# A change to a kernel

A Trainium2 kernel in raw Bass. Each change is traced through the code before it is run; then its result is given, and at the end why.

## The inputs

The reference program's inputs, by name, type and shape:

~~~text
L0_attn_x: float32 [2, 1024, 128]
L0_attn_Wq: float32 [128, 128]
L0_attn_bq: float32 [128]
L0_attn_Wk: float32 [128, 1024]
L0_attn_bk: float32 [1024]
L0_attn_Wv: float32 [128, 1024]
L0_attn_bv: float32 [1024]
L0_attn_Wo: float32 [1024, 128]
L0_attn_bo: float32 [128]
L0_attn_Wc: float32 [8, 64]
L0_ffn_group_centroids: float32 [8, 128]
L0_ffn_expert_centroids: float32 [32, 128]
L0_ffn_bias: float32 [32]
L0_ffn_wg: float32 [32, 128, 256]
L0_ffn_wu: float32 [32, 128, 256]
L0_ffn_wd: float32 [32, 256, 128]
L0_ffn_sg: float32 [128, 256]
L0_ffn_su: float32 [128, 256]
L0_ffn_sd: float32 [256, 128]
~~~

## The kernel

This version passes the check below. Parts that the changes do not touch are left out, as marked.

~~~python
from contextlib import ExitStack
import concourse.bass as bass
from concourse import mybir
F32 = mybir.dt.float32
F32R = mybir.dt.float32r
BF16 = mybir.dt.bfloat16
U32 = mybir.dt.uint32
I32 = mybir.dt.int32
ALU = mybir.AluOpType
ACT = mybir.ActivationFunctionType
AX = mybir.AxisListType
P = 128
B, T, D = 2, 1024, 128
NT = B * T // P
HT = T // P
E, G, K = 32, 8, 4
EG = E // G
KG = G // 2
HID = 256
HC = HID // P
CAP = int(B * T / E * K * 1.25)
PAIR = 2 * CAP
PT = PAIR // P
NPAIR = E // 2
SLOTS = E * CAP
SKIP = 2 * SLOTS
DX = D + 8
X_TOK, X_EXP = D, D + 1
RES = K * B * T
LAYER = 2 * RES
NH, LAT, HD = 16, 64, 8
HG = 4
NG = NH // HG
RW = 32
R0 = 2
VW = LAT + 1
SCALE = 1.0 / 8.0
NEG = -1.0e30
C_ID, C_TRI, C_CS, C_CT, C_I8, C_I32 = 0, 128, 256, 384, 512, 520
C_SQ, C_LQ, C_SK, C_LK, C_S2, C_L2, C_EPS, C_ONE = 552, 553, 554, 555, 556, 557, 558, 560
C_TOK, C_EID, C_K, C_N = 688, 704, 709, 713
ROWS = [(i, c, min(512, (i + 1) * P) if c == 0 else (i - 3) * P) for i in range(HT) for c in range(1 + i // 4)]
NS = 2 * len(ROWS)
CHUNKS = [(j, j * P, 512 - j * P, 0) for j in range(4)] + \
         [(j, max(512, j * P), 1024 - max(512, j * P), 1) for j in range(8)]
NC = len(CHUNKS)
SLOT = HG * NC
AT_QK, AT_SPLIT, AT_LN, AT_TR, AT_SC, AT_READ, AT_CNT, AT_S0 = 0, 2, 3, 10, 14, 16, 16, 18
AT_MAX, AT_MT, AT_QC = AT_S0 + NS, AT_S0 + NS + 2, AT_S0 + NS + 3
G_COMB, G_LN1, G_LN0, G_ROUTE = 0, 1, NG, NG + 1
def score_bank(f):
    return 2 if f == 2 else 6
def program(nc, x, Wq, bq, WkT, bk, Wv, bv, Wo, bo, WcT, gcen, ecen, ebias, wg, wu, wd, sg, su, sd, consts, out):
    xbuf = nc.dram_tensor("xbuf", [SLOTS, DX], F32).ap()
    ybuf = nc.dram_tensor("ybuf", [RES, D], F32).ap()
    x_t = x.rearrange("b (n p) d -> p (b n) d", p=P)
    out_t = out.rearrange("b (n p) d -> p (b n) d", p=P)
    with ExitStack() as ctx:
        def sb(name, shape, dt=F32):
            return ctx.enter_context(nc.sbuf_tensor(name, shape, dt))
        def sem(name):
            return ctx.enter_context(nc.semaphore(name))
        PS = ctx.enter_context(nc.psum_tensor("PS", [P, 8, 512], F32))
        def flat(b0, n):
            return PS[:, b0:b0 + n, :].rearrange("p b n -> p (b n)")
# ... lines 66 to 71 left out
        xs = sb("xs", [P, NT, D])
# ... lines 73 to 104 left out
        gate = sb("gate", [P, 2, HT * K])
# ... lines 106 to 113 left out
        yg = sb("yg", [P, HT, K, D])
# ... lines 115 to 137 left out
        M = sb("M", [P, HT, HG, RW])
# ... lines 139 to 141 left out
        area_v = sb("area_v", [P, HT * NH * VW + P - VW])
        def parts(area, first, *shapes):
            views, at = [], first
            for shape, pattern, sizes in shapes:
                v = area[:, at:at + shape]
                views.append(v.rearrange(pattern, **sizes) if pattern else v)
                at += shape
            assert at <= area.shape[1]
            return views
# ... lines 151 to 166 left out
        wgt, wut, wdt, xe = [wgt0, wgt1], [wut0, wut1], [wdt0, wdt1], [xe0, xe1]
        oh, pc, geq = parts(yg[:].rearrange("p t k d -> p (t k d)"), 0, *[(HT * K * E, "p (n e) -> p n e", dict(e=E))] * 2,
                            (HT * KG * G, "p (n e) -> p n e", dict(e=G)))
        yT = parts(area_v, 0, (T, None, None), (T, None, None))
        s_const = sem("s_const")
        s_x = sem("s_x")
        s_cen = sem("s_cen")
        s_w = sem("s_w")
        s_zero = sem("s_zero")
        s_fill = sem("s_fill")
        s_filly = sem("s_filly")
        s_cst = sem("s_cst")
        s_dve = sem("s_dve")
        s_act = sem("s_act")
        s_cn = sem("s_cn")
# ... lines 182 to 189 left out
        xnT_ps = sem("xnT_ps")
        xnT_ready = sem("xnT_ready")
        nrm_ready = sem("nrm_ready")
        sc_ready = sem("sc_ready")
# ... lines 194 to 197 left out
        cum_ready = sem("cum_ready")
        slot_ready = sem("slot_ready")
        scat = sem("scat")
        sh_gu = sem("sh_gu")
# ... lines 202 to 216 left out
        y_out = [sem(f"y_out{j}") for j in range(2)]
        gath = [sem(f"gath{t}") for t in range(HT)]
        comb = sem("comb")
        v_ps = sem("v_ps")
        v_a = sem("v_a")
# ... lines 222 to 243 left out
        N_W = 13 * 16
        @block.sync
        def _(sp):
            sp.dma_start(cst[:], consts).then_inc(s_const, 16)
            for h in range(4):
                sp.dma_start(xs[:, 4 * h:4 * h + 4, :], x_t[:, 4 * h:4 * h + 4, :]).then_inc(s_x, 16)
            sp.dma_start(cen[0:G, :], gcen).then_inc(s_cen, 16)
            sp.dma_start(cen[G:G + E, :], ecen).then_inc(s_cen, 16)
# ... lines 252 to 256 left out
            for k in range(4):
                sp.dma_start(xb_flat[:, k * zrow:(k + 1) * zrow], zt[:, 0:zrow]).then_inc(s_fill, 16)
            sp.dma_start(sgw[:], sg).then_inc(s_w, 16)
            sp.dma_start(suw[:], su).then_inc(s_w, 16)
            sp.dma_start(sdw[:], sd.rearrange("(c p) d -> p c d", p=P)).then_inc(s_w, 16)
            sp.dma_start(wkT, WkT).then_inc(s_w, 16)
            sp.dma_start(wq_in[:].rearrange("p h d -> p (h d)"), Wq).then_inc(s_w, 16)
            sp.dma_start(wv_in[:], Wv).then_inc(s_w, 16)
            sp.dma_start(wo_in[:], Wo.rearrange("(c p) d -> p c d", p=P)).then_inc(s_w, 16)
            for a in range(2):
                sp.dma_start(wcT[a * LAT:(a + 1) * LAT, a, :], WcT).then_inc(s_w, 16)
            sp.dma_start(bq2[:].rearrange("a h d -> a (h d)"), bq).then_inc(s_w, 16)
            sp.dma_start(bk2[:], bk).then_inc(s_w, 16)
            sp.dma_start(bvc[:], bv).then_inc(s_w, 16)
            sp.dma_start(bor[:], bo.rearrange("(a n) -> a n", a=1)).then_inc(s_w, 16)
            yb_flat = ybuf.rearrange("(p c) d -> p (c d)", p=P)
            for k in range(2):
                sp.dma_start(yb_flat[:, k * HG * T:(k + 1) * HG * T], zt).then_inc(s_filly, 16)
            def pair_in(L, n, j):
                if L or not isinstance(n, int) or n >= 2:
                    sp.wait_ge(y_sb, n * 2 + 2 * NPAIR * L)
                sp.dma_start(wgt[j], wg[bass.ds(n * 2, 2)].rearrange("e p h -> p e h")).then_inc(w_in[j], 16)
                sp.dma_start(wut[j], wu[bass.ds(n * 2, 2)].rearrange("e p h -> p e h")).then_inc(w_in[j], 16)
                for a in range(2):
                    sp.dma_start(wdt[j][:, a], wd[bass.ds(n * 2 + a, 1)].rearrange("e (c p) d -> p (e c) d", p=P))\
                        .then_inc(w_in[j], 16)
                sp.wait_ge(scat, 64 * 16 * (L + 1))
                sp.dma_start(xe[j], xbuf[bass.ds(n * PAIR, PAIR)].rearrange("(c p) d -> p c d", p=P)).then_inc(x_in[j], 16)
            def expert_pairs(L):
                for j in range(2):
                    pair_in(L, j, j)
                with sp.Fori(0, NPAIR // 2 - 1) as it:
                    for j in range(2):
                        pair_in(L, it * 2 + (j + 2), j)
            def results(L, H, t):
                if t == 0:
                    for j in range(2):
                        sp.wait_ge(y_out[j], 16 * PT * NPAIR // 2 * (L + 1))
                if 2 * L + H > 0:
                    sp.wait_ge(comb, (2 * L + H - 1) * HT + t + 1)
                tile = H * HT + t
                sp.dma_start(yg[:, t], ybuf[tile * P * K:(tile + 1) * P * K].rearrange("(p k) d -> p k d", k=K))\
                    .then_inc(gath[t], 16)
            expert_pairs(0)
            for t in range(HT):
# ... lines 302 to 315 left out
            for t in range(NT):
                if t < HT:
                    results(1, 1, t)
                sp.wait_ge(comb, NT + t + 1)
                sp.dma_start(out_t[:, t, :], xs[:, t, :]).then_inc(s_out, 16)
            sp.wait_ge(s_out, 16 * NT)
        @block.gpsimd
        def _(pool):
            for k in range(2):
                nc.gpsimd.memset(Kz[k][:].rearrange("p h t -> p (h t)").bitcast(F32), 0.0).then_inc(s_zero, 1)
            def scatter(L, H, lo, hi):
                pool.wait_ge(slot_ready, 2 * L + H + 1)
                pool.wait_ge(s_fill, 16 * 4)
                for t in range(lo, hi):
                    for k in range(K):
                        pool.indirect_dma_start(
                            xbuf[:, :], bass.IndirectOffsetOnAxis(ap=sidx[:, H, t * K + k:t * K + k + 1], axis=0),
                            xn[:, H * HT + t, :], None, bounds_check=SLOTS - 1, oob_is_err=False).then_inc(scat, 16)
            def results(L):
                pool.wait_ge(s_filly, 32)
                if L:
                    pool.wait_ge(comb, NT)
                with pool.Fori(0, NPAIR // 2) as it:
                    for j in range(2):
                        pool.wait_ge(y_sb, it * 4 + (2 * NPAIR * L + 2 * j + 4))
                        pool.sem_inc(y_begun, 1)
                        for t in range(PT):
                            pool.indirect_dma_start(
                                ybuf[:, :], bass.IndirectOffsetOnAxis(ap=yidx[:, j, t:t + 1], axis=0),
                                yo[j][:, t, :], None, bounds_check=RES - 1, oob_is_err=False).then_inc(y_out[j], 16)
# ... lines 346 to 352 left out
        def _(act):
# ... lines 354 to 357 left out
            nc.scalar.activation(csq[:, 1:2], csq[:, 0:1], ACT.Sqrt).then_inc(s_cn, 1)
            def ln_std_dev(r):
                act.wait_ge(ln_stat, r + 1)
                nc.scalar.activation(std[:], mv[:, :, 1], ACT.Sqrt, bias=cst[:, C_EPS:C_EPS + 1]).then_inc(ln_std, 1)
            def ln_scaled(r, H, norms):
                for q in range(2):
                    act.wait_ge(xnT_ps, 2 * r + q + 1)
                    nc.scalar.activation(xnT[:, H * T + 512 * q:H * T + 512 * q + 512], PS[:, q, :], ACT.Copy)\
                        .then_inc(xnT_ready, 1)
                if norms:
                    for t in range(HT):
                        act.wait_ge(xn_ready, HT * r + t + 1)
                        ins = nc.scalar.activation(sqj[:], xn[:, H * HT + t, 0:D], ACT.Square,
                                                   accum_out=ssq[:, t:t + 1])
                        ins.then_inc(s_act, 1)
                        n_act[0] += 1
                        act.wait_ge(s_act, n_act[0])
                    nc.scalar.activation(nrm[:, H, :], ssq[:], ACT.Sqrt).then_inc(nrm_ready, 1)
            n_act = [1]
            def gates(f):
                act.wait_ge(gd_ready, f + 1)
                nc.scalar.activation(ge[:, f % 2], gd[:, f % 2], ACT.Exp).then_inc(ge_ready, 1)
            def shared(L):
                for q in range(4):
                    for c in range(HC):
                        n = 8 * L + 2 * q + c
                        act.wait_ge(sh_gu, n + 1)
                        if n >= 4:
                            act.wait_ge(sh_h, n - 3)
                        nc.scalar.activation(sil[q % 2][:, c, :], PS[:, 2 + c, :], ACT.Silu).then_inc(sh_sil, 1)
            def experts(L):
                with act.Fori(0, NPAIR // 2) as it:
                    for j in range(2):
                        act.wait_ge(xeT_ps, it * 2 + (NPAIR * L + j + 1))
                        nc.scalar.activation(xeT[j][:], flat(0, 2)[:, 0:PAIR], ACT.Copy).then_inc(xeT_sb, 1)
                        for a in range(2):
                            for c in range(HC):
                                act.wait_ge(gu_ready, it * 8 + (4 * NPAIR * L + 4 * j + 2 * a + c + 1))
                                act.wait_ge(h_ready, it * 8 + (4 * NPAIR * L + 4 * j + 2 * a + c + 1))
                                nc.scalar.activation(sil[a][:, c, 0:CAP], PS[:, 2 + c, 0:CAP], ACT.Silu)\
                                    .then_inc(sil_ready, 1)
            def qk_round(Gi):
                for q, col in ((0, C_SQ), (1, C_SK)):
                    act.wait_ge(qk_ps, 2 * Gi + q + 1)
                    if Gi and q == 0:
                        act.wait_ge(qc_ready, Gi)
                    if Gi and q == 1:
                        act.wait_ge(kz_ready, 16 * HG * Gi)
                    nc.scalar.activation((Qn, Kn)[q][:], flat(2 * q, 2), ACT.Identity,
                                         scale=cst[:, col:col + 1]).then_inc(tq_ready, 1)
            def values(b):
                if b:
                    act.wait_ge(wo_ps, HT)
                for j in range(HT):
                    act.wait_ge(v_ps, HT * b + j + 1)
                    nc.scalar.activation(vs[:, j, 0:8, 0:LAT], PS[:, 2 * (j % 2), :].rearrange("p (h l) -> p h l", l=LAT),
                                         ACT.Copy).then_inc(v_a, 1)
            def heads(Gi):
                for n in range(SLOT):
                    N = SLOT * Gi + n
                    if n == AT_QK + 1 and Gi + 1 < B * NG:
                        qk_round(Gi + 1)
                    if n == AT_TR + 1 and Gi == G_LN1:
                        ln_scaled(3, 1, False)
                    if n == AT_TR + 1 and Gi == G_LN0:
                        ln_scaled(4, 0, True)
                    if n == AT_LN + 1 and Gi in (G_LN1, G_LN0):
                        ln_std_dev({G_LN1: 3, G_LN0: 4}[Gi])
                    if n == AT_S0 and Gi == G_ROUTE:
                        gates(2)
                    w = CHUNKS[n % NC][2]
                    act.wait_ge(st_ready, N + 1)
                    if N >= 4:
                        act.wait_ge(pv_done, N - 3)
                    nc.scalar.activation(pT[:, N % 4, 0:w], PS[:, 4 + N % 2, 0:w], ACT.Exp).then_inc(exp_done, 1)
            def out_rows(b):
                for i in range(HT):
                    n = HT * b + i
                    act.wait_ge(yt_ps, n + 1)
                    if n >= 2:
                        act.wait_ge(wo_ps, n - 1)
                    nc.scalar.activation(yT[i % 2][:, 0:512], PS[:, 2 * (i % 2), :], ACT.Copy).then_inc(yt_a, 1)
            for r, H, norms in ((0, 0, True), (1, 1, True)):
                ln_std_dev(r)
                ln_scaled(r, H, norms)
            gates(0)
            gates(1)
            shared(0)
            experts(0)
            ln_std_dev(2)
            ln_scaled(2, 0, False)
            for b in range(B):
                values(b)
                if b == 0:
                    qk_round(0)
                for g in range(NG):
                    heads(NG * b + g)
                out_rows(b)
            ln_std_dev(5)
            ln_scaled(5, 1, True)
            gates(3)
            shared(1)
            experts(1)
        @block.vector
        def _(dve):
            n_dve = [0]
            def link(ins):
                n_dve[0] += 1
                ins.then_inc(s_dve, 1)
                dve.wait_ge(s_dve, n_dve[0])
            tt, ts, stt = nc.vector.tensor_tensor, nc.vector.tensor_scalar, nc.vector.scalar_tensor_tensor
            nc.vector.memset(wcT[:], 0.0).then_inc(s_zero, 1)
            nc.vector.memset(M[:], 0.0)
            nc.vector.memset(mxp[:], -3.0e38)
            nc.vector.memset(wqx[:], 0.0)
            nc.vector.memset(wkx[:], 0.0)
            nc.vector.memset(bqf[:], 0.0)
            link(nc.vector.memset(bkf[:], 0.0))
            nc.vector.memset(bkf[:, :, 0:R0], 1.0)
            nc.vector.memset(ones2[:].bitcast(F32), 1.0)
            nc.vector.memset(xn[:, :, D:DX], 0.0)
            nc.vector.memset(st[:], 0.0)
            nc.vector.memset(mv[:], 0.0).then_inc(h_ready, 2)
            nc.vector.memset(rn[:], 0.0).then_inc(y_sb, 2)
            nc.vector.memset(rec[:], 0.0).then_inc(y_ps, 2)
            nc.vector.memset(gsum[:], 0.0)
            nc.vector.memset(mxm[:], 0.0)
            dve.wait_ge(s_const, 16)
            nc.vector.tensor_copy(identb[:], ident)
# ... lines 487 to 493 left out
            link(nc.vector.reciprocal(csq[:, 3:4], csq[:, 2:3]))
            ts(cenn[:], cen[:], csq[:, 3:4], None, ALU.mult).then_inc(s_cnn, 1)
            dve.wait_ge(s_ct, 1)
            nc.vector.tensor_copy(cenT[:], PS[:, 6, 0:G + E]).then_inc(s_ctc, 1)
            def fold():
                dve.wait_ge(s_w, N_W)
                dve.wait_ge(s_wk, 1)
                for r in range(3):
                    c = slice(R0 + HD * r, R0 + HD * r + HD)
                    ts(wqx[:, :, c], wq_in[:], SCALE, None, ALU.mult)
                    ts(bqf[:, :, c], bq2[:], SCALE, None, ALU.mult)
                    nc.vector.tensor_copy(wkx[:, :, c], PS[:, 6, 0:P].rearrange("p (h d) -> p h d", d=HD))
                    link(nc.vector.tensor_copy(bkf[:, :, c], PS[0:2, 7, 0:P].rearrange("p (h d) -> p h d", d=HD)))
                nc.vector.tensor_copy(brow[:], PS[0:1, 7, P:2 * P])
                for src, dst in ((bqf, bqx), (bkf, bkx)):
                    f = src[:].rearrange("p h r -> p (h r)")
                    link(ts(bqs[:].bitcast(F32R), f, cst[0:2, C_S2:C_S2 + 1], None, ALU.mult))
                    link(stt(dst[:], f, cst[0:2, C_L2:C_L2 + 1], bqs[:], ALU.mult, ALU.add))
                nc.vector.memset(rstd[:], 0.0).then_inc(s_ax, 1)
            def ln(r, H):
                t0 = H * HT
                for t in range(HT):
                    ins = nc.vector.bn_stats(st[:, t, :], xs[:, t0 + t, :])
                link(ins)
                for t in range(HT):
                    ins = nc.vector.bn_aggr(mv[:, t, :], st[:, t, :])
                ins.then_inc(ln_stat, 1)
                dve.wait_ge(ln_std, r + 1)
                link(nc.vector.reciprocal(rstd[:], std[:]))
                if r >= 2:
                    dve.wait_ge(scat, 64 * 16)
                for t in range(HT):
                    ts(xn[:, t0 + t, 0:D], xs[:, t0 + t, :], mv[:, t, 0:1], rstd[:, t:t + 1], ALU.subtract, ALU.mult)\
                        .then_inc(xn_ready, 1)
            def route_scores(f, H):
                bank = score_bank(f)
                dve.wait_ge(nrm_ready, f + 1)
                link(ts(rn[:], nrm[:, H, :], 1e-12, None, ALU.max))
                link(nc.vector.reciprocal(rn[:], rn[:]))
                dve.wait_ge(sc_ready, f + 1)
                sc = PS[:, bank, 0:HT * (G + E)].rearrange("p (t n) -> p t n", n=G + E)
                link(tt(gs[:], sc[:, :, 0:G], rn[:].unsqueeze(2).broadcast_to([P, HT, G]), ALU.mult))
                tt(es[:], sc[:, :, G:G + E], rn[:].unsqueeze(2).broadcast_to([P, HT, E]), ALU.mult).then_inc(sc_read, 1)
            def route_choice(f, H):
                dve.wait_ge(sc_read, f + 1)
                link(tt(es[:], es[:], ebb[:].unsqueeze(1).broadcast_to([P, HT, E]), ALU.add))
                for t in range(HT):
                    ins = nc.vector.max(v8[:, t, :], gs[:, t, :])
# ... lines 542 to 546 left out
                link(tt(geq[:], cst[:, C_I8:C_I8 + G].unsqueeze(1).broadcast_to([P, HT * KG, G]),
                        idf[:].rearrange("p t k -> p (t k)").unsqueeze(2).broadcast_to([P, HT * KG, G]), ALU.is_equal))
                link(nc.vector.tensor_reduce(gm[:], geq[:].rearrange("p (t k) g -> p t g k", k=KG), AX.X, ALU.add))
                ts(pen[:], gm[:], 1.0e9, -1.0e9, ALU.mult, ALU.add)
                gmf = gm[:].rearrange("p t g -> p (t g)").unsqueeze(2).broadcast_to([P, HT * G, EG])
                pnf = pen[:].rearrange("p t g -> p (t g)").unsqueeze(2).broadcast_to([P, HT * G, EG])
                mkf = mk[:].rearrange("p t (g e) -> p (t g) e", e=EG)
                link(tt(mkf, es[:].rearrange("p t (g e) -> p (t g) e", e=EG), gmf, ALU.mult))
                link(tt(mkf, mkf, pnf, ALU.add))
                for t in range(HT):
                    ins = nc.vector.max(v8[:, t, :], mk[:, t, :])
# ... lines 558 to 565 left out
                with nc.allow_low_precision("zeros and ones"):
                    nc.vector.tensor_reduce(sel[:, H * HT:H * HT + HT, :], oh[:].rearrange("p (t k) e -> p t e k", k=K),
                                            AX.X, ALU.add).then_inc(sel_ready, 1)
            def route_slots(f, H):
                dve.wait_ge(ge_ready, f + 1)
                link(nc.vector.tensor_reduce(gsum[:], ge[:, H], AX.X, ALU.add))
                link(nc.vector.reciprocal(gsum[:], gsum[:]))
                tt(ge[:, H], ge[:, H], gsum[:].unsqueeze(2).broadcast_to([P, HT, K]), ALU.mult)
                dve.wait_ge(cum_ready, f + 1)
                cnt = PS[:, score_bank(f) + 1, H * HT * E:(H + 1) * HT * E].rearrange("p (t e) -> p t e", e=E)
                link(tt(pc[:].rearrange("p (t k) e -> p t k e", k=K), oh[:].rearrange("p (t k) e -> p t k e", k=K),
                        cnt.unsqueeze(2).broadcast_to([P, HT, K, E]), ALU.mult))
                link(nc.vector.tensor_reduce(pos[:], pc[:], AX.X, ALU.add))
                ts(over[:], pos[:], float(CAP), float(SKIP), ALU.is_gt, ALU.mult)
                ts(keep[:], pos[:], float(CAP), 0.5, ALU.is_le, ALU.mult)
                link(stt(slf[:], eif[:].rearrange("p t k -> p (t k)"), float(CAP), pos[:], ALU.mult, ALU.add))
                nc.vector.tensor_copy(xn[:, H * HT:H * HT + HT, X_EXP:X_EXP + K], eif[:])
                ts(xn[:, H * HT:H * HT + HT, X_TOK], cst[:, C_TOK + H * HT:C_TOK + H * HT + HT],
                   float(LAYER * (f // 2)), None, ALU.add)
                link(tt(gate[:, H, :], ge[:, H].rearrange("p t k -> p (t k)"), keep[:], ALU.mult))
                stt(sidx[:, H, :], slf[:], -1.0, over[:], ALU.add, ALU.add).then_inc(slot_ready, 1)
            def shared(L):
                for q in range(4):
                    for c in range(HC):
                        n = 8 * L + 2 * q + c
                        dve.wait_ge(sh_sil, n + 1)
                        if n >= 4:
                            dve.wait_ge(sh_y, (n - 4) // 2 + 1)
                        tt(hb[q % 2][:, c, :], sil[q % 2][:, c, :], PS[:, 4 + c, :], ALU.mult).then_inc(sh_h, 1)
                    if q:
                        shared_x(L, q - 1)
                shared_x(L, 3)
            def shared_x(L, q):
                dve.wait_ge(sh_y, 4 * L + q + 1)
                xq = xs[:, 4 * q:4 * q + 4, :].rearrange("p t d -> p (t d)")
                stt(xq, PS[:, 6 + q % 2, :], 0.5, xq, ALU.mult, ALU.add).then_inc(sh_x, 1)
            def result_rows(L, it, j):
                def step(i):
                    return it * 8 + (4 * NPAIR * L + 4 * j + i)
                dve.wait_ge(x_in[j], it * 16 + (16 * NPAIR // 2 * L + 16))
                tt(hit[:], xe[j][:, :, X_EXP:X_EXP + K], eid[:].unsqueeze(2).broadcast_to([P, PT, K]), ALU.is_equal)\
                    .then_inc(idx_step, 1)
                dve.wait_ge(idx_step, step(1))
                ts(eid[:], eid[:], 2.0, None, ALU.add)
                tt(hit[:], hit[:], cst[:, C_K:C_K + K].unsqueeze(1).broadcast_to([P, PT, K]), ALU.mult).then_inc(idx_step, 1)
                dve.wait_ge(idx_step, step(2))
                nc.vector.tensor_reduce(kth[:], hit[:], AX.X, ALU.add).then_inc(idx_step, 1)
                dve.wait_ge(idx_step, step(3))
                if L or not isinstance(it, int) or it:
                    dve.wait_ge(y_out[j], it * (16 * PT) + 16 * PT * NPAIR // 2 * L)
                stt(yidx[:, j, :], kth[:], float(LAYER * (L + 1)), xe[j][:, :, X_TOK], ALU.add, ALU.subtract)\
                    .then_inc(idx_step, 1)
                dve.wait_ge(idx_step, step(4))
            def experts(L):
                link(nc.vector.tensor_copy(eid[:], cst[:, C_EID:C_EID + PT]))
                two_pairs(L, 0)
                with dve.Fori(0, NPAIR // 2 - 1) as it:
                    two_pairs(L, it + 1)
            def two_pairs(L, it):
                for j in range(2):
                    for a in range(2):
                        for c in range(HC):
                            dve.wait_ge(sil_ready, it * 8 + (4 * NPAIR * L + 4 * j + 2 * a + c + 1))
                            if c == 0:
                                dve.wait_ge(y_ps, it * 4 + (2 * NPAIR * L + 2 * j + a) + 1)
                            tt(hb[a][:, c, 0:CAP], sil[a][:, c, 0:CAP], PS[:, 4 + c, 0:CAP], ALU.mult)\
                                .then_inc(h_ready, 1)
                    result_rows(L, it, j)
                    for a in range(2):
                        dve.wait_ge(y_ps, it * 4 + (2 * NPAIR * L + 2 * j + a + 3))
                        ya = PS[:, 6 + a, 0:3 * D].rearrange("p (t d) -> p t d", d=D)
                        if a == 0:
                            nc.vector.tensor_copy(yo[j][:, 0:2, :], ya[:, 0:2, :])
                            nc.vector.tensor_copy(yo[j][0:64, 2, :], ya[0:64, 2, :]).then_inc(y_sb, 1)
                        else:
                            nc.vector.tensor_copy(yo[j][64:P, 2, :], ya[64:P, 0, :])
                            nc.vector.tensor_copy(yo[j][:, 3:5, :], ya[:, 1:3, :]).then_inc(y_sb, 1)
            def combine(L, H):
                for t in range(HT):
                    dve.wait_ge(gath[t], 16 * (2 * L + H + 1))
                    xt = xs[:, H * HT + t, :]
                    for k in range(K):
                        ins = stt(xt, yg[:, t, k, :], gate[:, H, t * K + k:t * K + k + 1], xt, ALU.mult, ALU.add)
                        if k < K - 1:
                            link(ins)
                    ins.then_inc(comb, 1)
                dve.wait_ge(comb, HT * (2 * L + H + 1))
            def qk_parts(Gi):
                for q, (dst, col) in enumerate(((Qn, C_LQ), (Kn, C_LK))):
                    dve.wait_ge(tq_ready, 2 * Gi + q + 1)
                    stt(dst[:], flat(2 * q, 2), cst[:, col:col + 1], dst[:].bitcast(F32), ALU.mult, ALU.add)\
                        .then_inc(qk_split, 1)
            def row_max(Gi, s):
                i, c, w = ROWS[s // 2]
                hp = s % 2
                dve.wait_ge(s_ready, NS * Gi + s + 1)
                nc.vector.tensor_reduce(mxp[:, i, c, 2 * hp:2 * hp + 2], PS[:, 2 * hp:2 * hp + 2, 0:w], AX.X, ALU.max)\
                    .then_inc(smax, 1)
            def max_parts(Gi):
                dve.wait_ge(smax, NS * Gi + NS)
                link(tt(mxm[:], mxp[:, :, 0, :], mxp[:, :, 1, :], ALU.max))
                if Gi:
                    dve.wait_ge(mt_ready, Gi)
                link(ts(M[:, :, :, 0].bitcast(F32R), mxm[:], -1.0, None, ALU.mult))
                stt(M[:, :, :, 1].bitcast(F32R), mxm[:], -1.0, M[:, :, :, 0], ALU.mult, ALU.subtract)\
                    .then_inc(m_ready, 1)
            def q_with_max(Gi):
                dve.wait_ge(mt_ready, Gi + 1)
                tt(Qc[Gi % 2][:], flat(0, 2), Qn[:].bitcast(F32), ALU.add).then_inc(qc_ready, 1)
            def normalise(Gi, hh, half):
                X = HG * Gi + hh
                dve.wait_ge(pv_done, SLOT * Gi + NC * hh + (4 if half == 0 else NC))
                o = PS[:, 6 + half, :].rearrange("p (t l) -> p t l", l=P)
                link(nc.vector.reciprocal(rec[:, half], o[:, :, LAT:VW]))
                h = (Gi % NG) * HG + hh
                tt(os_[:, 4 * half:4 * half + 4, h * LAT:(h + 1) * LAT], o[:, :, 0:LAT],
                   rec[:, half].broadcast_to([P, 4, LAT]), ALU.mult).then_inc(norm_done, 1)
            def values(b):
                if b:
                    dve.wait_ge(wo_ps, HT)
                nc.vector.memset(area_v[:, HT * NH * VW:], 0.0)
                nc.vector.memset(vs[:, :, :, LAT:VW], 1.0)
                for j in range(HT):
                    dve.wait_ge(v_ps, HT * b + j + 1)
                    nc.vector.tensor_copy(vs[:, j, 8:16, 0:LAT],
                                          PS[:, 2 * (j % 2) + 1, :].rearrange("p (h l) -> p h l", l=LAT)).then_inc(v_d, 1)
            def heads(Gi):
                for n in range(SLOT):
                    if n % NC == 6:
                        normalise(Gi, n // NC, 0)
                    if n % NC == 2 and n > NC:
                        normalise(Gi, n // NC - 1, 1)
                    if Gi + 1 < B * NG:
                        if n == AT_SPLIT:
                            qk_parts(Gi + 1)
                        if AT_S0 <= n < AT_MAX:
                            row_max(Gi + 1, n - AT_S0)
                        if n == AT_MAX:
                            max_parts(Gi + 1)
                        if n == AT_QC:
                            q_with_max(Gi + 1)
                    if n == AT_LN:
                        if Gi == G_COMB:
                            combine(0, 1)
                        if Gi == G_LN1:
                            ln(3, 1)
                        if Gi == G_LN0:
                            ln(4, 0)
                        if Gi == G_ROUTE:
                            route_choice(2, 0)
                    if n == AT_READ and Gi == G_LN0:
                        route_scores(2, 0)
                    if n == AT_READ and Gi == G_ROUTE:
                        route_slots(2, 0)
                normalise(Gi, HG - 1, 1)
            def out_rows(b):
                for i in range(HT):
                    n = HT * b + i
                    dve.wait_ge(yt_ps, n + 1)
                    if n >= 2:
                        dve.wait_ge(wo_ps, n - 1)
                    nc.vector.tensor_copy(yT[i % 2][:, 512:1024], PS[:, 2 * (i % 2) + 1, :]).then_inc(yt_d, 1)
                    if i:
                        add_x(b, i - 1)
                add_x(b, HT - 1)
                dve.wait_ge(wo_x, HT * (b + 1))
            def add_x(b, i):
                dve.wait_ge(wo_ps, HT * b + i + 1)
                xt = xs[:, HT * b + i, :]
                tt(xt, PS[:, 6 + i % 2, 0:D], xt, ALU.add).then_inc(wo_x, 1)
            dve.wait_ge(s_x, 64)
            ln(0, 0)
            ln(1, 1)
            for f in range(2):
                for step in (route_scores, route_choice, route_slots):
                    step(f, f)
            fold()
            shared(0)
            experts(0)
            combine(0, 0)
            ln(2, 0)
            for b in range(B):
                values(b)
                if b == 0:
                    qk_parts(0)
                    for s in range(NS):
                        row_max(0, s)
                    max_parts(0)
                    q_with_max(0)
                for g in range(NG):
                    heads(NG * b + g)
                out_rows(b)
            ln(5, 1)
            for step in (route_scores, route_choice, route_slots):
                step(3, 1)
            shared(1)
            experts(1)
            combine(1, 0)
            combine(1, 1)
        @block.tensor
        def _(pe):
            mm = nc.tensor.matmul
            def ln(r, H):
                for q in range(2):
                    for t in range(4):
                        tile = 4 * q + t
                        pe.wait_ge(xn_ready, HT * r + tile + 1)
                        ins = nc.tensor.transpose(PS[:, q, t * P:(t + 1) * P], xn[:, H * HT + tile, 0:D], ident)
                    ins.then_inc(xnT_ps, 1)
            def scores(f, r, H):
                pe.wait_ge(xnT_ready, 2 * r + 2)
                for t in range(HT):
                    c0 = (H * HT + t) * P
                    ins = mm(PS[:, score_bank(f), t * (G + E):(t + 1) * (G + E)], xnT[:, c0:c0 + P], cenT[:], start=True, stop=True)
                ins.then_inc(sc_ready, 1)
            def counts(f, H):
                pe.wait_ge(sel_ready, f + 1)
                t0, t1 = H * HT, H * HT + HT
                def cols(a, b):
                    return PS[:, score_bank(f) + 1, a * E:b * E]
                for j in range(t1 - 1):
                    a = max(j + 1, t0)
                    mm(cols(a, t1).rearrange("p (t e) -> p t e", e=E), onesb[:],
                       sel[:, j:j + 1, :].broadcast_to([P, t1 - a, E]), start=(j == 0), stop=False, skip_group_check=True)
                mm(cols(t0, t1), trib[:], sel[:, t0:t1, :].rearrange("p t e -> p (t e)"), start=False, stop=True,
                   skip_group_check=True).then_inc(cum_ready, 1)
            def shared(L):
                def down(q):
                    pe.wait_ge(sh_h, 8 * L + 2 * q + 2)
                    if q >= 2:
                        pe.wait_ge(sh_x, 4 * L + q - 1)
                    for c in range(HC):
                        for t in range(4):
                            ins = mm(PS[:, 6 + q % 2, t * D:(t + 1) * D], hb[q % 2][:, c, t * P:(t + 1) * P], sdw[:, c, :],
                                     start=(c == 0 and t == 0), stop=(c == HC - 1), skip_group_check=True)
                    ins.then_inc(sh_y, 1)
                for q in range(4):
                    for c in range(HC):
                        n = 8 * L + 2 * q + c
                        if q:
                            pe.wait_ge(sh_h, n - 1)
                        rhs = xnT[:, 512 * q:512 * q + 512]
                        mm(PS[:, 2 + c, :], sgw[:, c * P:(c + 1) * P], rhs, start=True, stop=True)
                        mm(PS[:, 4 + c, :], suw[:, c * P:(c + 1) * P], rhs, start=True, stop=True).then_inc(sh_gu, 1)
                    if q:
                        down(q - 1)
                down(3)
            def experts(L):
                pe.wait_ge(sh_x, 4 * L + 4)
                with pe.Fori(0, NPAIR // 2) as it:
                    for j in range(2):
                        pe.wait_ge(x_in[j], it * 16 + (16 * NPAIR // 2 * L + 16))
                        for t in range(PT):
                            ins = nc.tensor.transpose(flat(0, 2)[:, t * P:(t + 1) * P], xe[j][:, t, 0:D], ident)
                        ins.then_inc(xeT_ps, 1)
                        pe.wait_ge(w_in[j], it * 64 + (64 * NPAIR // 2 * L + 64))
                        pe.wait_ge(xeT_sb, it * 2 + (NPAIR * L + j + 1))
                        for a in range(2):
                            gate_up(L, it, j, a)
                            if a:
                                down(L, it, j, 0)
                        down(L, it, j, 1)
            def gate_up(L, it, j, a):
                rhs = xeT[j][:, a * CAP:(a + 1) * CAP]
                for c in range(HC):
                    pe.wait_ge(h_ready, it * 8 + (4 * NPAIR * L + 4 * j + 2 * a + c + 1))
                    mm(PS[:, 2 + c, 0:CAP], wgt[j][:, a, c * P:(c + 1) * P], rhs, start=True, stop=True)
                    mm(PS[:, 4 + c, 0:CAP], wut[j][:, a, c * P:(c + 1) * P], rhs, start=True, stop=True)\
                        .then_inc(gu_ready, 1)
            def down(L, it, j, a):
                pe.wait_ge(y_sb, it * 4 + (2 * NPAIR * L + 2 * j + a + 1))
                tiles = ((0, P, 0, 0), (P, P, 0, 1), (2 * P, 64, 0, 2)) if a == 0 else \
                    ((64, P, 0, 1), (64 + P, P, 0, 2), (0, 64, 64, 0))
                for c in range(HC):
                    pe.wait_ge(h_ready, it * 8 + (4 * NPAIR * L + 4 * j + 2 * a + c + 3))
                    for n, (col, m, p0, t) in enumerate(tiles):
                        ins = mm(PS[p0:p0 + m, 6 + a, t * D:(t + 1) * D], hb[a][:, c, col:col + m], wdt[j][:, a, c, :],
                                 start=(c == 0 and n == 0) , stop=(c == HC - 1), skip_group_check=True)
                ins.then_inc(y_ps, 1)
            def values(b):
                for j in range(HT):
                    if j >= 2:
                        pe.wait_ge(v_a, HT * b + j - 1)
                        pe.wait_ge(v_d, HT * b + j - 1)
                    for c in range(2):
                        ins = mm(PS[:, 2 * (j % 2) + c, :], xnT[:, (HT * b + j) * P:(HT * b + j + 1) * P],
                                 wv_in[:, 512 * c:512 * c + 512], start=True, stop=True)
                    ins.then_inc(v_ps, 1)
                pe.wait_ge(v_a, HT * (b + 1))
                pe.wait_ge(v_d, HT * (b + 1))
            def qk(Gi):
# ... lines 857 to 859 left out
                if Gi == G_LN1 + 2:
                    pe.wait_ge(xnT_ready, 8)
                gc = slice(g * HG * RW, (g + 1) * HG * RW)
                for q, (w, bias) in enumerate(((wqx, bqx), (wkx, bkx))):
                    for c in range(2):
                        o = PS[:, 2 * q + c, :]
                        mm(o, w[:].rearrange("p h r -> p (h r)")[:, gc], xnT[:, b * T + 512 * c:b * T + 512 * c + 512],
                           start=True, stop=False)
                        ins = mm(o, bias[:, gc], ones2[:], start=False, stop=True)
                    ins.then_inc(qk_ps, 1)
            def s_rows(Gi, s):
                i, c, w = ROWS[s // 2]
                hp = s % 2
                if s == 0:
                    if Gi == G_LN1 + 1:
                        pe.wait_ge(xnT_ready, 8)
                    if Gi == G_LN0 + 1:
                        pe.wait_ge(sc_read, 3)
                    if Gi == G_ROUTE + 1:
                        pe.wait_ge(slot_ready, 3)
                    pe.wait_ge(qk_split, 2 * Gi + 2)
                    pe.wait_ge(kz_ready, 16 * HG * (Gi + 1))
# ... lines 882 to 884 left out
                for hh in range(2):
                    o = PS[:, 2 * hp + hh, 0:w]
                    ins = mm(o, Qn[:, i * P:(i + 1) * P], Kz[Gi % 2][:, 2 * hp + hh, 512 * c:512 * c + w],
                             start=True, stop=not diag)
                    if diag:
                        ins = mm(o[:, w - P:w], identb[:], causS[:], start=False, stop=True)
                ins.then_inc(s_ready, 1)
            def max_rows(Gi):
                pe.wait_ge(m_ready, Gi + 1)
                for i in range(HT):
                    ins = nc.tensor.transpose(flat(0, 2)[:, i * P:(i + 1) * P], M[:, i].rearrange("p h r -> p (h r)"), ident)
                ins.then_inc(mt_ready, 1)
            def s_cols(Gi, n):
                N = SLOT * Gi + n
                j, t0, w, _ = CHUNKS[n % NC]
                if N >= 2:
                    pe.wait_ge(exp_done, N - 1)
                diag = t0 == j * P
                o = PS[:, 4 + N % 2, 0:w]
                ins = mm(o, Kz[Gi % 2][:, n // NC, j * P:(j + 1) * P], Qc[Gi % 2][:, t0:t0 + w], start=True, stop=not diag)
                if diag:
                    ins = mm(o[:, 0:P], identb[:], causT[:], start=False, stop=True)
                ins.then_inc(st_ready, 1)
            def pv(Gi, n):
                N = SLOT * Gi + n
                j, t0, w, half = CHUNKS[n % NC]
                X = HG * Gi + n // NC
                first = n % NC == (0 if half == 0 else 4)
                if first and X:
                    pe.wait_ge(norm_done, 2 * X - 1 + half)
                pe.wait_ge(exp_done, N + 1)
                h = (Gi % NG) * HG + n // NC
                for k in range(w // P):
                    i = t0 // P + k
                    ins = mm(PS[:, 6 + half, (i % 4) * P:(i % 4 + 1) * P], pT[:, N % 4, k * P:(k + 1) * P],
                             area_v[:, (j * NH + h) * VW:(j * NH + h) * VW + P],
                             start=(first and k == 0), stop=(i == j), skip_group_check=True)
                ins.then_inc(pv_done, 1)
            def heads(Gi):
                pe.wait_ge(qc_ready, Gi + 1)
                for n in range(SLOT):
# ... lines 926 to 932 left out
                            s_rows(Gi + 1, n - AT_S0)
                        if n == AT_MT:
                            max_rows(Gi + 1)
                    if n == AT_TR and Gi in (G_LN1, G_LN0):
                        pe.wait_ge(qk_split, 2 * Gi + 4)
                        ln(*{G_LN1: (3, 1), G_LN0: (4, 0)}[Gi])
                    if n == AT_SC and Gi == G_LN0:
                        scores(2, 4, 0)
                    if n == AT_CNT and Gi == G_ROUTE:
                        pe.wait_ge(qk_split, 2 * Gi + 4)
                        counts(2, 0)
                pv(Gi, SLOT - 2)
                pv(Gi, SLOT - 1)
            def out_rows(b):
                pe.wait_ge(norm_done, 2 * NH * (b + 1))
                for i in range(HT):
                    n = HT * b + i
                    if i >= 2:
                        pe.wait_ge(yt_a, n - 1)
                        pe.wait_ge(yt_d, n - 1)
                    for c in range(8):
                        ins = nc.tensor.transpose(flat(2 * (i % 2), 2)[:, c * P:(c + 1) * P], os_[:, i, c * P:(c + 1) * P], ident)
                    ins.then_inc(yt_ps, 1)
                    if i:
                        out_proj(b, i - 1)
                out_proj(b, HT - 1)
                pe.wait_ge(wo_x, HT * (b + 1))
            def out_proj(b, i):
                n = HT * b + i
                pe.wait_ge(yt_a, n + 1)
                pe.wait_ge(yt_d, n + 1)
                if i >= 2:
                    pe.wait_ge(wo_x, n - 1)
                o = PS[:, 6 + i % 2, 0:D]
                mm(o, cst[0:1, C_ONE:C_ONE + P], brow[:], start=True, stop=False)
                for c in range(8):
                    ins = mm(o, yT[i % 2][:, c * P:(c + 1) * P], wo_in[:, c, :], start=False, stop=(c == 7))
                ins.then_inc(wo_ps, 1)
            pe.wait_ge(s_const, 16)
            pe.wait_ge(s_cst, 1)
            pe.wait_ge(s_cnn, 1)
            nc.tensor.transpose(PS[:, 6, 0:G + E], cenn[:], ident[0:G + E, 0:G + E]).then_inc(s_ct, 1)
            pe.wait_ge(s_w, N_W)
            pe.wait_ge(s_ctc, 1)
            ln(0, 0)
            scores(0, 0, 0)
            ln(1, 1)
            pe.wait_ge(sc_read, 1)
            scores(1, 1, 1)
            counts(0, 0)
            counts(1, 1)
            pe.wait_ge(slot_ready, 2)
            wc2 = wcT[:].rearrange("p a d -> p (a d)")
            for c in range(8):
                mm(PS[:, 6, c * 2 * HD:(c + 1) * 2 * HD], wkT[:, c * P:(c + 1) * P], wc2, start=True, stop=True)
                mm(PS[0:2, 7, c * 2 * HD:(c + 1) * 2 * HD], bk2[:, c, :], wc2, start=True, stop=True)
            mm(PS[0:1, 7, P:2 * P], cst[0:1, C_ONE:C_ONE + 1], bor[:], start=True, stop=False)
            for c in range(8):
                ins = mm(PS[0:1, 7, P:2 * P], bvc[:, c:c + 1], wo_in[:, c, :], start=False, stop=(c == 7))
            ins.then_inc(s_wk, 1)
            pe.wait_ge(s_ax, 1)
            shared(0)
            experts(0)
            ln(2, 0)
            pe.wait_ge(xnT_ready, 6)
            for b in range(B):
                values(b)
                if b == 0:
                    qk(0)
                    for s in range(NS):
                        s_rows(0, s)
                    max_rows(0)
                for g in range(NG):
                    heads(NG * b + g)
                out_rows(b)
            ln(5, 1)
            scores(3, 5, 1)
            counts(3, 1)
            pe.wait_ge(slot_ready, 4)
            shared(1)
            experts(1)
_INS = ['L0_attn_x', 'L0_attn_Wq', 'L0_attn_bq', 'L0_attn_Wk', 'L0_attn_bk', 'L0_attn_Wv', 'L0_attn_bv', 'L0_attn_Wo',
        'L0_attn_bo', 'L0_attn_Wc', 'L0_ffn_group_centroids', 'L0_ffn_expert_centroids', 'L0_ffn_bias', 'L0_ffn_wg',
        'L0_ffn_wu', 'L0_ffn_wd', 'L0_ffn_sg', 'L0_ffn_su', 'L0_ffn_sd']
def shape_constants():
    import numpy as np
    c = np.zeros((P, C_N), np.float32)
    p, q = np.arange(P)[:, None], np.arange(P)[None, :]
    c[:, C_ID:C_ID + P] = p == q
    c[:, C_TRI:C_TRI + P] = p <= q
    c[:, C_CS:C_CS + P] = np.where(q > p, NEG, 0.0)
    c[:, C_CT:C_CT + P] = np.where(p > q, NEG, 0.0)
    c[:, C_I8:C_I8 + G] = np.arange(G)
    c[:, C_I32:C_I32 + E] = np.arange(E)
# ... lines 1027 to 1039 left out
def layouts(inputs):
    import numpy as np
    a = {n: np.asarray(inputs[n]) for n in _INS[1:10]}
    pairs = NH * LAT // P
    return {
        'L0_attn_bq': np.stack([a['L0_attn_bq']] * 2),
        'L0_attn_Wk': a['L0_attn_Wk'].T.reshape(pairs, P, D).transpose(1, 0, 2).reshape(P, -1),
        'L0_attn_bk': np.stack([a['L0_attn_bk'].reshape(pairs, P).T] * 2, axis=2),
        'L0_attn_bv': a['L0_attn_bv'].reshape(pairs, P).T,
        'L0_attn_Wc': a['L0_attn_Wc'].T,
    }
def kernel(**inputs):
# ... lines 1052 to 1058 left out
    for name in _INS:
        a = _np.ascontiguousarray(laid.get(name, inputs[name]))
        arrays[f"in_{name}_dram"] = a
        args.append(nc.dram_tensor(f"in_{name}_dram", a.shape, _mybir.dt.from_np(a.dtype), kind="ExternalInput").ap())
    arrays["in_consts_dram"] = shape_constants()
    args.append(nc.dram_tensor("in_consts_dram", (P, C_N), _mybir.dt.float32, kind="ExternalInput").ap())
    args.append(nc.dram_tensor("out_0_dram", (B, T, D), _mybir.dt.float32, kind="ExternalOutput").ap())
# ... lines 1066 to 1069 left out
~~~

## The check

Each version is built for the chip and then run in the instruction-level simulator with its race detector on. The run must end, and the outputs must be finite and agree with the reference within bounds. A version can fail by a data race, a semaphore race, a deadlock, NaN or inf, wrong values, a read of memory that it has not written, or a refusal by the build. The simulator fills memory that was never written with NaN and refuses most reads of bytes that still belong to an earlier tile.

## Change 1, to the kernel above

~~~diff
--- before.py
+++ after.py
@@ -437,11 +437,10 @@
                     if n >= 2:
                         act.wait_ge(wo_ps, n - 1)
                     nc.scalar.activation(yT[i % 2][:, 0:512], PS[:, 2 * (i % 2), :], ACT.Copy).then_inc(yt_a, 1)
-            for r, H, norms in ((0, 0, True), (1, 1, True)):
-                ln_std_dev(r)
-                ln_scaled(r, H, norms)
-            gates(0)
-            gates(1)
+            for H in range(2):
+                ln_std_dev(H)
+                ln_scaled(H, H, True)
+                gates(H)
             shared(0)
             experts(0)
             ln_std_dev(2)
@@ -641,14 +640,20 @@
                             nc.vector.tensor_copy(yo[j][64:P, 2, :], ya[64:P, 0, :])
                             nc.vector.tensor_copy(yo[j][:, 3:5, :], ya[:, 1:3, :]).then_inc(y_sb, 1)
             def combine(L, H):
-                for t in range(HT):
-                    dve.wait_ge(gath[t], 16 * (2 * L + H + 1))
-                    xt = xs[:, H * HT + t, :]
+                for t0 in range(0, HT, 4):
                     for k in range(K):
-                        ins = stt(xt, yg[:, t, k, :], gate[:, H, t * K + k:t * K + k + 1], xt, ALU.mult, ALU.add)
-                        if k < K - 1:
-                            link(ins)
-                    ins.then_inc(comb, 1)
+                        for t in range(t0, t0 + 4):
+                            if k == 0:
+                                dve.wait_ge(gath[t], 16 * (2 * L + H + 1))
+                            else:
+                                dve.wait_ge(s_dve, n_dve[0] - 3)
+                            xt = xs[:, H * HT + t, :]
+                            ins = stt(xt, yg[:, t, k, :], gate[:, H, t * K + k:t * K + k + 1], xt, ALU.mult, ALU.add)
+                            if k < K - 1:
+                                ins.then_inc(s_dve, 1)
+                                n_dve[0] += 1
+                            else:
+                                ins.then_inc(comb, 1)
                 dve.wait_ge(comb, HT * (2 * L + H + 1))
             def qk_parts(Gi):
                 for q, (dst, col) in enumerate(((Qn, C_LQ), (Kn, C_LK))):
@@ -734,9 +739,8 @@
                 xt = xs[:, HT * b + i, :]
                 tt(xt, PS[:, 6 + i % 2, 0:D], xt, ALU.add).then_inc(wo_x, 1)
             dve.wait_ge(s_x, 64)
-            ln(0, 0)
-            ln(1, 1)
             for f in range(2):
+                ln(f, f)
                 for step in (route_scores, route_choice, route_slots):
                     step(f, f)
             fold()
@@ -972,15 +976,17 @@
             pe.wait_ge(s_cst, 1)
             pe.wait_ge(s_cnn, 1)
             nc.tensor.transpose(PS[:, 6, 0:G + E], cenn[:], ident[0:G + E, 0:G + E]).then_inc(s_ct, 1)
-            pe.wait_ge(s_w, N_W)
             pe.wait_ge(s_ctc, 1)
             ln(0, 0)
             scores(0, 0, 0)
+            counts(0, 0)
+            pe.wait_ge(xnT_ready, 2)
             ln(1, 1)
             pe.wait_ge(sc_read, 1)
             scores(1, 1, 1)
-            counts(0, 0)
+            pe.wait_ge(slot_ready, 1)
             counts(1, 1)
+            pe.wait_ge(s_w, N_W)
             pe.wait_ge(slot_ready, 2)
             wc2 = wcT[:].rearrange("p a d -> p (a d)")
             for c in range(8):
~~~

### Trace

1. Hunks in the diff's order.
   - ACT prologue: order becomes `ln_std_dev(0), ln_scaled(0), gates(0)`, then the same for 1. Touches `std`, `xnT`, `nrm`, `ge`; banks 0 and 1; `ln_std`, `xnT_ready`, `ge_ready`.
   - DVE `combine`: tiles in groups of four, k outside t. `link` is replaced by `dve.wait_ge(s_dve, n_dve[0] - 3)`. Touches `xs`, `yg`, `gate`; `gath`, `s_dve`, `comb`.
   - DVE prologue: `ln(f, f)` moves inside the f loop, so `ln(1, 1)` follows `route_slots(0, 0)`.
   - PE prologue: `s_w` wait moved down, `counts(0, 0)` moved before `ln(1, 1)`, waits `xnT_ready >= 2` and `slot_ready >= 1` added. Banks 0, 1, 6, 7.

2. Does the new prologue close a waiting cycle? PE `ln(0)` needs `xn_ready` 1..8 from DVE `ln(0)`, which needs `ln_std` 1 from ACT. ACT `ln_scaled(0)` gives `xnT_ready` 2 and `nrm_ready` 1. PE `scores(0)` gives `sc_ready` 1; DVE `route_scores(0)` gives `sc_read` 1 and `route_choice(0)` gives `sel_ready` 1. PE `counts(0)` gives `cum_ready` 1. ACT `gates(0)` waits `gd_ready` 1, whose increment lies in omitted lines of `route_choice`, and gives `ge_ready` 1. DVE `route_slots(0)` then has both inputs, and `slot_ready` becomes 1. DVE `ln(1)` gives `ln_stat` 2, ACT is by then at `ln_std_dev(1)`, and PE is at `ln(1)` with `xn_ready` 9..16. `scores(1)` needs `xnT_ready` 4; `counts(1)` needs `sel_ready` 2. No cycle among printed lines.

3. Banks 0 and 1: can PE `ln(1)` overwrite them under ACT's copy? `scores(0)` already waits `xnT_ready` 2, and the new wait repeats it. Both ACT reads are complete.

4. Bank 6: `scores(0)` follows `pe.wait_ge(s_ctc, 1)`, so the `cenT` copy has read it. `scores(1)` follows `sc_read >= 1`, incremented by the second DVE reader, the first being linked. Ordered.

5. Bank 7: `counts(0)` starts with `start=True` at j=0 on columns of tiles 1..7. The clear covers the whole bank, so tile 0's columns are overwritten by the last matmul. `counts(1)` clears the bits again but not the data. DVE reads tiles 0..7 in `route_slots(0)` from the same bank, and `slot_ready >= 1` follows that linked read, so PE and DVE do not meet there.

6. Moved `s_w`: what does PE read before it now? `ident` (`s_const`), `cenn` (`s_cnn`), `xn` (`xn_ready`), `xnT` (`xnT_ready`), `cenT` (`s_ctc`), `sel` (`sel_ready`), and `onesb`, `trib`. The writers of the last two are in omitted lines, but the old code read them no more strictly, apart from `s_w`, which counts DMA loads. The `wkT` matmuls still follow `s_w >= N_W`.

7. Reused small tiles: `mv` is rewritten by `ln(1)` after DVE waited `ln_std` 1, which ACT's read raised. `std` is rewritten by ACT after `ln_stat` 2, later than DVE's linked reciprocal. `xn` tiles 8..15 are written while the Pool scatter may read tiles 0..7; these are disjoint.

8. `combine`, first group. Let N be `n_dve[0]` on entry. With k=0, the four instructions take counts N+1..N+4, each after its `gath[t]`. With k=1, t=0: `n_dve` is N+4, the wait is N+1, which is tile 0's k=0 result. Then t=1: `n_dve` N+5, wait N+2. t=2: N+3. t=3: N+4. All right, since ScalarE and VectorE queues are strict FIFO and only DVE increments `s_dve`.

9. k=2: t=0 waits N+5, t=1 N+6, t=2 N+7, t=3 N+8. The k=1 results have exactly these counts. The k=2 results become N+9 (tile 0), N+10 (tile 1), N+11 (tile 2), N+12 (tile 3).

10. k=3: the branch `else: ins.then_inc(comb, 1)` does not advance `n_dve`. t=0: `n_dve` N+12, wait N+9, correct. t=1: `n_dve` is still N+12, so the wait is again N+9, while tile 1 needs N+10. t=2 needs N+11 and waits N+9. t=3 needs N+12 and waits N+9. The sliding distance of three holds only while every instruction increments.

11. Does another line order these? Tile 1's k=3 instruction reads and writes `xs[:, 1, :]`, last written by the k=2 instruction with count N+10. Between them on DVE stand k=2 for tiles 2 and 3, and k=3 for tile 0; the only waits there are N+7, N+8 and N+9. None covers N+10. The final `dve.wait_ge(comb, ...)` comes after all of it. So the read-after-write and write-after-write on `xs` are unordered.

12. Could engine order stand in? The Trainium skill's VectorE page says the DRAIN does not make a same-engine read-after-write safe. It does note that in its measurement one intervening DVE op removed the stale read, and here three intervene, so stale values are unlikely in the simulator. That is an observation about timing, not an ordering. The kernel itself waits for every such dependence, as in `link(ins)` of the old `combine`, and a detector that follows semaphores sees none here.

13. Second group, t0=4: entry count is N+12. k=1 waits N+13.. correctly, and k=3 for tiles 5, 6, 7 waits N+21 where N+22, N+23, N+24 are needed. The same gap recurs in each of the four calls.

14. `comb` and SP: `comb` increments still come in tile order 0..3 then 4..7, so `results` waiting for `comb` at `t + 1` frees the right `yg[:, t]`. In the last SP loop, t=0 waits `comb` 17, which needs `gath` 0..3 of half (1,0); none of these depends on `results(1,1,·)`. No hang is visible; SP's other interleaving is in omitted lines.

15. Weighing. The prologue reordering closes at every printed access; its riskiest one, `counts(1)` in bank 7, is closed by `slot_ready >= 1`. The fault is in `combine`: at k=3 three of four tiles per group touch `xs` with no wait on the writer. It is present in every schedule, first in `combine(0, 0)`. The forecast is a race report there; the small remaining doubt is that intervening same-engine operations are accepted as order.

Verdict before the run: it fails with a data race (chance of passing: 10 in 100).

### Result

The version failed with a data race.

~~~text
RaceCondition: Single-core race (core 0)
READ(xs) without proper synchronization with prior op WRITE(xs) which is DVE instruction #443, but this READ is only synchronized with DVE instructions through #442.
Prior Instruction I-2960 : DVE TensorScalarPtr wait:S[s_dve]>=64 out=[dt.float32@xs_set+128:[[2048, 128], [1, 128]]] in=[dt.float32@yg_set+768:[[4096, 128], [1, 128]], dt.float32@gate_set+6:[[64, 128], [1, 1]], dt.float32@xs_set+128:[[2048, 128], [1, 128]]] op0=AluOpType.mult reverse0=False op1=AluOpType.add reverse1=False apply_transpose=False is_tensor_scalar_addr=False is_scalar_tensor_tensor=True is_tensor_tensor_scan=False negate_second_output=False  update:S[s_dve]++1
Current Instruction I-2968 : DVE TensorScalarPtr wait:S[s_dve]>=67 out=[dt.float32@xs_set+128:[[2048, 128], [1, 128]]] in=[dt.float32@yg_set+896:[[4096, 128], [1, 128]], dt.float32@gate_set+7:[[64, 128], [1, 1]], dt.float32@xs_set+128:[[2048, 128], [1, 128]]] op0=AluOpType.mult reverse0=False op1=AluOpType.add reverse1=False apply_transpose=False is_tensor_scalar_addr=False is_scalar_tensor_tensor=True is_tensor_tensor_scan=False negate_second_output=False  update:S[comb]++1
~~~

## Trying a fix

Step 10 found this. Offset 128 in `xs` is tile 1, and `gate` elements 6 and 7 mean k=2 and k=3. With N=58, I-2960 waits 64 and I-2968 waits 67, whereas #443, the k=2 write, supplies 68. The wait must advance with t.

~~~diff
--- before.py
+++ after.py
@@ -647,5 +647,5 @@
                                 dve.wait_ge(gath[t], 16 * (2 * L + H + 1))
                             else:
-                                dve.wait_ge(s_dve, n_dve[0] - 3)
+                                dve.wait_ge(s_dve, n_dve[0] - 3 + (t - t0 if k == K - 1 else 0))
                             xt = xs[:, H * HT + t, :]
                             ins = stt(xt, yg[:, t, k, :], gate[:, H, t * K + k:t * K + k + 1], xt, ALU.mult, ALU.add)
~~~

At k=3 the four waits become N+9 to N+12, exactly the k=2 results of the four tiles; for k=1 and k=2 nothing changes. The second group shifts by 12 and ends at N+24, which already issued instructions supply, so no deadlock arises. `comb` keeps its order and count. The remaining risk is a hidden fault in later code, such as the second-layer `combine` calls or the routing that shares `yg`; the printed waits appear to cover both. Chance of passing: 91 in 100.

The patched version passed the check.

The pass confirms that the k=3 waits now name each tile's own k=2 result, in both groups and in all calls of `combine`; the patched version was not run on a chip. The patch cures the fault and gives up nothing of the change: tiles stay interleaved in groups of four, and no other place needs mending. The reordered prologue passed only together with the patched `combine`, so no run tested it alone.

## Why change 1 failed

The rule: between two DVE instructions the checker accepts a read-after-write only when a wait that covers the writer, or an explicit drain, stands between them. Before the change `link(ins)` gave that wait after each k<3 step on the same tile.

On a chip (not run) harm is unlikely: the VectorE page of the Trainium skill says DRAIN does not protect a same-engine read, but reports that one intervening DVE op removed the stale read.

The trace in hindsight. The forecast was right. Steps 10 and 11 decided it, and they hold. The result settles the doubt in step 15: three intervening DVE instructions are not accepted as order by the checker. Step 12 is wrong in one inference: the measurement that it cites was made on trn2 and gives no ground for calling stale values unlikely in the simulator. Step 2 rested on the unprinted `gd_ready` increment, step 6 on unprinted writers of `onesb` and `trib`, step 14 on unprinted SP lines. The fix's remark that the printed waits cover the later `combine` calls and `yg` rests on left-out lines too: SP's calls of `results` for the first layer and part of `route_choice` are not printed. The patched version keeps the reordered prologue and passes, so no second fault shows there in the simulator.

To carry over. When an interleaved loop waits at a fixed distance behind a running semaphore count, check the last inner pass where the increment goes to another semaphore: the count stops and the distance no longer names the right writer.
